# A change to a kernel

A Trainium2 kernel in raw Bass. Each change is traced through the code before it is run; then its result is given, and at the end why.

## The inputs

From the reference program:

~~~python
kernel_name = 'mk_metaformer_d1_conv_nhwc128_r4_08de2f'
~~~

The reference program's inputs, by name, type and shape:

~~~text
x: float32 [16, 56, 56, 32]
L0_conv_w_qkv: float32 [32, 96]
L0_conv_b_qkv: float32 [96]
L0_conv_w_proj: float32 [32, 32]
L0_conv_b_proj: float32 [32]
L0_conv_rel_table: float32 [169, 4]
L0_ffn_router_w: float32 [32, 8]
L0_ffn_router_b: float32 [8]
L0_ffn_expert_w: float32 [8, 32, 32]
L0_ffn_expert_b: float32 [8, 32]
~~~

## The kernel

This version passes the check below. Parts that the changes do not touch are left out, as marked.

~~~python
from contextlib import ExitStack
import numpy as np
import concourse.bass as bass
from concourse import mybir
F32 = mybir.dt.float32
F32R = mybir.dt.float32r
BF16 = mybir.dt.bfloat16
ALU = mybir.AluOpType
ACT = mybir.ActivationFunctionType
AX = mybir.AxisListType.X
IMAGES, SIDE, C = 16, 56, 32
WS, SHIFT, HEADS = 7, 3, 4
D = C // HEADS
SCALE = float(D) ** -0.5
N = WS * WS
E = 8
UNITS = 16
ROWS = 2 * SIDE
A = 4
Q = 16
TOK = A * WS
COLS = Q * N
HALF = COLS // 2
EVEN = N + 1
PAD = 64
SLOT = 32
HN = HEADS * N
GROUPS = 4
LN1_EPS, LN2_EPS = 1e-6, 1e-5
# ... lines 30 to 41 left out
NORM1 = ("load", "norm1_center", "norm1_square", "norm1_scale")
PRE_ORDER = ("keep", "xt", "xt", "prepare", "qk", "qk", "qk", "qk", "place", "v", "v", "ob", "ob", "obt", "obt")
LATE = ("final", "store")
SIDE_TASKS = {
# ... lines 46 to 49 left out
    (4, 0): [("norm2_scale", 0), ("v", 0)], (4, 2): [("v", 1)], (5, 0): [("ob", 0)],
# ... lines 51 to 57 left out
    (14, 1): [("mix", 12), ("norm1_scale", 0)], (14, 2): [("mix", 13)],
    (15, 0): [("mix", 14)], (15, 1): [("mix", 15)], (15, 2): [("mix", 16), ("mix_drain", 1)],
}
class Unit:
# ... lines 62 to 64 left out
    def has_before(self, back):
        return self.number is None or self.number >= back
    def before(self, back):
        return Unit(self.n - back, None, None)
# ... lines 69 to 72 left out
def macro_step(older, post, att, ahead, next_unit):
# ... lines 74 to 79 left out
    for s in range(Q):
        yield "scores", att, s
        yield from side((s, 0))
        unit, q = (att, s + AHEAD) if s + AHEAD < Q else (ahead, s + AHEAD - Q)
# ... lines 84 to 89 left out
        if s % 4 == 0:
            unit = att if s else post
            if unit is not None:
                yield "normalise", unit, (s // 4 - 1) % GROUPS
# ... lines 94 to 96 left out
        if s % 4 == SHIFT_STEP:
            g = (s // 4 + 1) % GROUPS
            if g or ahead is not None:
                yield "shift", att if g else ahead, g
def program(eng):
    unit = [fixed(n) for n in range(UNITS)] + [None, None]
# ... lines 103 to 124 left out
    yield "normalise", unit[UNITS - 1], GROUPS - 1
# ... lines 126 to 134 left out
def shape_constants():
    jj, ii = np.arange(N) // WS, np.arange(N) % WS
    late = lambda t: (t >= WS - SHIFT).astype(int)
    mask = np.zeros((128, 4, PAD), np.float32)
    for kind in range(4):
        for g in range(2):
            region = late(ii) * (kind & 1) + 2 * late(jj) * ((kind >> 1) & g)
            mask[PAD * g:PAD * g + N, kind, :N] = np.where(region[:, None] != region[None, :], -100.0, 0.0)
    shift_sel = np.zeros((128, 4, 2, 2, PAD), np.float32)
    for part in range(2):
        for q in range(4):
            for a in range(A):
                shift_sel[16 * part + 4 * q + a, q, a // 2, a % 2, :N] = 1.0
    z_sel = np.zeros((128, 128), np.float32)
    for h in range(HEADS):
        for s in range(16):
            z_sel[SLOT * h + 16 + s, SLOT * h + s] = 1.0
            z_sel[SLOT * h + 16 + s, SLOT * h + 16 + s] = 1.0
    weight_sel = np.zeros((96, 2, A, 4, C), np.float32)
    for part in range(3):
        for a in range(A):
            for e in range(E):
                weight_sel[32 * part + 8 * a + e, e // 4, a, e % 4, :] = 1.0
    first3 = np.zeros((128, 128), np.float32)
    first3[:3] = 1.0
# ... lines 160 to 169 stand in the diff
def side_by_side(parts, cols):
    whole = np.zeros((128, sum(cols.values())), np.float32)
    c0 = 0
    for name, n in cols.items():
        flat = parts[name].reshape(parts[name].shape[0], n)
        whole[:flat.shape[0], c0:c0 + n] = flat
        c0 += n
    return whole
def laid_out_weights(w_qkv, b_qkv, w_proj, b_proj, router_w, router_b, expert_w, expert_b):
    zeros = lambda *shape: np.zeros(shape, np.float32)
# ... lines 180 to 183 left out
    wr = zeros(A, C, A, E)
    we = expert_w.reshape(2, 4, C, C).transpose(1, 2, 0, 3)
    biases = zeros(A, C, 4)
    eb_raw = zeros(3, A, E, A, C)
# ... lines 188 to 200 left out
    rows = lambda t, n: np.ascontiguousarray(t).reshape(n, -1)
    return side_by_side({
        "wq": rows(wq, 128), "wk": rows(wk, 128), "biases": rows(biases, 128), "wv": rows(wv, 128),
        "w_proj_o": rows(w_proj_o, 128), "w_proj_b": rows(w_proj_b, 128), "wr": rows(wr, 128),
        "rb": np.broadcast_to(router_b, (128, E)), "bv_raw": np.broadcast_to(b_qkv[2 * C:], (3, C)),
        "eb_raw": rows(eb_raw, 96), "we": rows(we, 128),
    }, WEIGHT_COLS)
def metaformer_block(nc, x, weights, rel_table, consts, consts_bf16, out):
    with ExitStack() as ctx:
        def sb(name, shape, dt=F32):
            return ctx.enter_context(nc.sbuf_tensor(name, shape, dt))
        def bank(name):
            return ctx.enter_context(nc.psum_tensor(name, [128, 512], F32))
        weight_tile = sb("weight_tile", [128, sum(WEIGHT_COLS.values())])
        const_tile = sb("const_tile", [128, sum(CONST_COLS.values())])
        const_bf16_tile = sb("const_bf16_tile", [128, sum(CONST_BF16_COLS.values())], BF16)
        part = {}
        for tile, cols in ((weight_tile, WEIGHT_COLS), (const_tile, CONST_COLS), (const_bf16_tile, CONST_BF16_COLS)):
            c0 = 0
            for name, n in cols.items():
                part[name] = tile[:, c0:c0 + n]
# ... lines 222 to 228 stand in the diff
        wv = part["wv"].rearrange("p (g s c) -> p g s c", g=2, s=2)
        w_proj_o = part["w_proj_o"].rearrange("p (g c) -> p g c", g=2)
        w_proj_b = part["w_proj_b"].rearrange("p (b s a c) -> p b s a c", b=2, s=2, a=A)
        wr = part["wr"].rearrange("p (a e) -> p a e", a=A)
        we = part["we"].rearrange("p (s c) -> p s c", s=2)
        biases = part["biases"]
        rb = part["rb"][0:ROWS, :]
        eb_raw, bv_raw = part["eb_raw"][0:96, :], part["bv_raw"][0:3, :]
        rel_raw = sb("rel_raw", [128, WS, WS, HEADS])
        bt = sb("bt", [128, HEADS, 4, PAD])
        eb_rest = sb("eb_rest", [96, 128])
        eb = sb("eb", [96, 3, 128], BF16)
        bv_rest = sb("bv_rest", [3, C])
# ... lines 242 to 248 stand in the diff
        sq = sb("sq", [ROWS, WS, A, C])
        st1 = sb("st1", [ROWS, 5, TOK])
        xt = sb("xt", [128, Q, WS, WS])
        qp, kp = sb("qp", [128, Q, N]), sb("kp", [128, Q, PAD])
        qbd = [sb(f"qbd{i}", [128, Q, HEADS, N]) for i in range(2)]
        kz = [sb(f"kz{i}", [128, Q, A, PAD]) for i in range(2)]
        vb = [sb(f"vb{i}", [128, Q, 2, HEADS, SLOT]) for i in range(2)]
        obs = sb("obs", [128, 8, 2, 2, 2, 16])
        obt = [sb(f"obt{i}", [128, 2, 8, N]) for i in range(2)]
        mx = [sb(f"mx{i}", [2 * N, 2, 4, A]) for i in range(2)]
# ... lines 259 to 262 left out
        rz = [sb(f"rz{i}", [128, 4, 2, N]) for i in range(2)]
        on = sb("on", [128, 2, Q, N])
        ym = sb("ym", [128, WS, ROWS])
        x2, xc2 = sb("x2", [ROWS, WS, A, C]), sb("xc2", [ROWS, WS, A, C])
        yo = sb("yo", [ROWS, A, WS, C])
        st2 = sb("st2", [ROWS, 5, TOK])
        x2t = sb("x2t", [128, COLS])
        logits, pick1, pick2 = (sb(n, [ROWS, TOK, E]) for n in ("logits", "pick1", "pick2"))
        tmp, mixw = sb("tmp", [ROWS, TOK, E]), sb("mixw", [ROWS, TOK, E])
        top = sb("top", [ROWS, 8, TOK])
        w_parts = sb("w_parts", [ROWS, WS, 3, A * E], BF16)
        wt = sb("wt", [96, COLS], BF16)
        x4 = sb("x4", [128, A, COLS])
        zt = sb("zt", [128, A, HALF])
        ps_max, ps_scores, ps_pv, ps_small = bank("ps_max"), bank("ps_scores"), bank("ps_pv"), bank("ps_small")
        ps_pre, ps_acc = bank("ps_pre"), bank("ps_acc")
# ... lines 279 to 294 stand in the diff
        }
        def sem(name):
            return ctx.enter_context(nc.semaphore(name))
        x_loaded = sem("x_loaded")
        x_kept_ready = sem("x_kept_ready")
        out_stored = sem("out_stored")
        sum1 = sem("sum1")
        mean1 = sem("mean1")
# ... lines 303 to 309 stand in the diff
        mean2 = sem("mean2")
# ... lines 311 to 317 stand in the diff
        pre_drained = sem("pre_drained")
        q_placed = sem("q_placed")
        k_placed = sem("k_placed")
        max_filled = sem("max_filled")
        max_taken = sem("max_taken")
        shift_rounded = sem("shift_rounded")
        shift_split = sem("shift_split")
        shift_turned = sem("shift_turned")
        shift_rows_ready = sem("shift_rows_ready")
        scores_filled = sem("scores_filled")
        probs_ready = sem("probs_ready")
# ... lines 329 to 334 stand in the diff
        acc_drained = sem("acc_drained")
        rng_filled = sem("rng_filled")
        rng_drained = sem("rng_drained")
        top2_step = sem("top2_step")
        gap_exp = sem("gap_exp")
        x4_ready = sem("x4_ready")
        mixed = sem("mixed")
        zeroed = sem("zeroed")
        zeroed_even = sem("zeroed_even")
        zeroed_odd = sem("zeroed_odd")
        odd_v_zeroed = sem("odd_v_zeroed")
        consts_loaded = sem("consts_loaded")
# ... lines 347 to 351 left out
        def upto(name, unit, i=None):
            k = per_unit[name]
            return unit.n * k + (k if i is None else i + 1)
        def over(s, n):
            return s.unsqueeze(2).to_broadcast([s.shape[0], s.shape[1], n])
        def pieces(dram, tile, unit):
            view = tile.rearrange("p j k c -> p (j k) c")
            for b in range(2):
                for r0, r1 in ROW_CUTS:
                    for c0, c1 in COL_CUTS:
                        h = (r0 + SHIFT) % SIDE
                        w = (TOK * unit.par + c0 + SHIFT) % SIDE
                        yield (view[SIDE * b + r0:SIDE * b + r1, c0:c1, :],
                               dram[unit.slab * 2 + b, h:h + r1 - r0, w:w + c1 - c0, :])
        def rel_loads():
            line = (2 * WS - 1) * HEADS
            for g in range(2):
                for mj in range(WS):
                    row = PAD * g + mj * WS
# ... lines 371 to 375 left out
        def _(sp):
            def load(v, _):
                if v.has_before(1):
                    sp.wait_ge(centered1, upto("centered1", v.before(1)))
                    sp.wait_ge(x_kept_ready, upto("x_kept_ready", v.before(1)))
                for tile, dram in pieces(x, xin, v):
                    sp.dma_start(tile, dram).then_inc(x_loaded, 16)
            def keep(v, _):
                sp.wait_ge(x_loaded, upto("x_loaded", v))
                if v.has_before(2):
                    sp.wait_ge(rng_drained, upto("rng_drained", v.before(2), 1))
                sp.dma_start(x_kept[v.par].rearrange("p j k c -> p (j k c)"),
                             xin.rearrange("p j k c -> p (j k c)")).then_inc(x_kept_ready, 16)
            def place(v, _):
                sp.wait_ge(pre_drained, upto("pre_drained", v, 5))
                if v.has_before(2):
                    sp.wait_ge(scores_filled, upto("scores_filled", v.before(2)))
# ... lines 393 to 404 left out
            def replicate(w, _):
                sp.wait_ge(rng_drained, upto("rng_drained", w, 3))
                if w.has_before(1):
                    sp.wait_ge(mixed, upto("mixed", w.before(1)))
# ... lines 409 to 411 left out
            def store(w, _):
# ... lines 413 to 426 left out
            sp.wait_ge(out_stored, UNITS * per_unit["out_stored"])
        @block.gpsimd
        def _(pool):
            def norm1_center(v, _):
                pool.wait_ge(mean1, upto("mean1", v))
                if v.has_before(1):
                    pool.wait_ge(pre_filled, upto("pre_filled", v.before(1), 1))
                nc.gpsimd.tensor_tensor(
                    xc1[:, :, :, :], xin.rearrange("p j k c -> p k j c"),
# ... lines 436 to 443 stand in the diff
                nc.gpsimd.tensor_tensor(xc, xc, over(st1[:, 4, :], C), ALU.mult).then_inc(normed1, 1)
            def norm2_center(w, _):
                pool.wait_ge(mean2, upto("mean2", w))
                if w.has_before(1):
                    pool.wait_ge(rng_filled, upto("rng_filled", w.before(1)))
                nc.gpsimd.tensor_tensor(
# ... lines 450 to 457 stand in the diff
                nc.gpsimd.tensor_tensor(xc, xc, over(st2[:, 4, :], C), ALU.mult).then_inc(normed2, 1)
            def normalise(u, g):
                pool.wait_ge(sums_inverted, upto("sums_inverted", u, g))
                pool.wait_ge(pv_drained, upto("pv_drained", u, g))
                if g == 0:
                    if u.has_before(1):
                        pool.wait_ge(projected, upto("projected", u.before(1), 1))
# ... lines 465 to 471 stand in the diff
                if step == "norm1_center":
                    norm1_center(unit, i)
                elif step == "norm1_scale":
                    norm1_scale(unit, i)
                elif step == "norm2_center":
                    norm2_center(unit, i)
                elif step == "norm2_scale":
                    norm2_scale(unit, i)
                elif step == "normalise":
                    normalise(unit, i)
# ... lines 482 to 486 left out
        def _(act):
            def norm1_square(v, _):
                if v.has_before(3):
                    act.wait_ge(sqsum2, upto("sqsum2", v.before(3)))
                else:
                    if v.has_before(1):
                        act.wait_ge(sqsum1, upto("sqsum1", v.before(1)))
                act.wait_ge(centered1, upto("centered1", v))
                nc.scalar.activation(sq[:, :, :, :], xc1[:, :, :, :], ACT.Square).then_inc(squared1, 1)
            def norm2_square(w, _):
                if w.number is None or w.number + 2 < UNITS:
                    act.wait_ge(sqsum1, upto("sqsum1", Unit(w.n + 2, None, None)))
                else:
# ... lines 500 to 505 stand in the diff
                if i == 0:
                    if v.has_before(1):
                        act.wait_ge(pre_filled, upto("pre_filled", v.before(1), 7))
                nc.scalar.copy(xt[:, :, k0:k1, :].rearrange("p q k i -> p k q i"),
                                    ps_pre[:, 0:(k1 - k0) * ROWS].rearrange("p (k q i) -> p k q i", q=Q, i=WS)).then_inc(pre_drained, 1)
            def qk_drain(v, i):
                act.wait_ge(pre_filled, upto("pre_filled", v, 2 + i))
                src = ps_pre[:, 0:HALF].rearrange("p (q n) -> p q n", n=N)
                if i < 2:
                    if v.has_before(1):
                        act.wait_ge(q_placed, upto("q_placed", v.before(1)))
                    ins = nc.scalar.activation(qp[:, 8 * i:8 * i + 8, :], src, ACT.Identity,
                                               bias=biases[:, 3:4], scale=SCALE)
                else:
                    if v.has_before(1):
                        act.wait_ge(k_placed, upto("k_placed", v.before(1)))
                    ins = nc.scalar.activation(kp[:, 8 * (i - 2):8 * (i - 2) + 8, 0:N], src, ACT.Identity,
                                               bias=biases[:, 1:2])
                ins.then_inc(pre_drained, 1)
            def v_drain(v, i):
                act.wait_ge(pre_filled, upto("pre_filled", v, 6 + i))
                if v.has_before(2):
                    act.wait_ge(pv_done, upto("pv_done", v.before(2)))
                if v.number == 1:
                    act.wait_ge(odd_v_zeroed, 2)
                for g in range(2):
                    r = slice(PAD * g, PAD * g + N)
# ... lines 533 to 536 left out
            def ob_drain(v, i):
                act.wait_ge(pre_filled, upto("pre_filled", v, 8 + i))
                if i == 0:
                    if v.has_before(1):
                        act.wait_ge(pre_filled, upto("pre_filled", v.before(1)))
# ... lines 542 to 545 left out
            def obt_drain(v, i):
                act.wait_ge(pre_filled, upto("pre_filled", v, 10 + i))
                if i == 0:
                    if v.has_before(2):
                        act.wait_ge(projected, upto("projected", v.before(2), 1))
                nc.scalar.copy(
                    obt[v.par][:, :, 4 * i:4 * i + 4, :].rearrange("p s i n -> p i s n"),
                    ps_pre[:, :].rearrange("p (i s n) -> p i s n", s=2, n=PAD)[:, :, :, 0:N]).then_inc(pre_drained, 1)
            def shift_drain(u, g):
# ... lines 555 to 557 left out
                else:
                    if u.has_before(1):
                        act.wait_ge(scores_filled, upto("scores_filled", u.before(1), 4 * (g + 2) + 3))
                if u.number == 0 and g == 1:
                    act.wait_ge(zeroed_odd, 1)
                nc.scalar.copy(mr[g % 2][0:32, :], ps_small[0:32, 0:HN // 2].bitcast(BF16)).then_inc(shift_rows_ready, 1)
            def exponentials(u, q):
# ... lines 565 to 567 left out
                else:
                    if u.has_before(1):
                        act.wait_ge(pv_done, upto("pv_done", u.before(1), q + Q - 2))
                nc.scalar.activation(pt[q % 2][:, :, :, :].rearrange("p s h n -> p (s h n)"),
                                          ps_scores[:, 0:2 * HN], ACT.Exp).then_inc(probs_ready, 1)
            def pv_drain(u, g):
                act.wait_ge(pv_done, upto("pv_done", u, 4 * g + 3))
                if g >= 2:
                    act.wait_ge(o_normed, upto("o_normed", u, g - 2))
                else:
# ... lines 578 to 583 stand in the diff
                    if w.has_before(1):
                        act.wait_ge(rng_filled, upto("rng_filled", w.before(1)))
                nc.scalar.activation(
                    ym[:, :, SIDE * b:SIDE * b + SIDE].rearrange("p k (i j) -> p i k j", j=WS),
                    ps_acc[:, 0:HALF].rearrange("p (i k j) -> p i k j", k=WS, j=WS), ACT.Identity,
                    bias=biases[:, 2:3]).then_inc(acc_drained, 1)
            def x2t_drain(w, i):
                act.wait_ge(rng_filled, upto("rng_filled", w, 2 + i))
                if i == 0:
                    if w.has_before(1):
                        act.wait_ge(x4_ready, upto("x4_ready", w.before(1)))
                c0, c1 = (0, 4 * ROWS) if i == 0 else (4 * ROWS, COLS)
                nc.scalar.copy(x2t[:, c0:c1], ps_rng[i][:, 0:c1 - c0]).then_inc(rng_drained, 1)
            def top2_exp(w, _):
                act.wait_ge(top2_step, upto("top2_step", w, GAP_STEP))
                nc.scalar.activation(top[:, 3, :], top[:, 2, :], ACT.Exp).then_inc(gap_exp, 1)
            def wt_drain(w, _):
                act.wait_ge(rng_filled, upto("rng_filled", w, 5))
                nc.scalar.copy(wt[:, :], ps_rng[1][0:96, 0:COLS // 2].bitcast(BF16)).then_inc(rng_drained, 1)
            def mix_drain(w, half):
                act.wait_ge(mixed, upto("mixed", w, 2 * half + 1))
                if half == 0:
                    act.wait_ge(rng_filled, upto("rng_filled", w, 1))
                nc.scalar.copy(ym[:, :, :].rearrange("p k r -> p (k r)")[:, HALF * half:HALF * half + HALF],
                                    ps_acc[:, 0:HALF]).then_inc(acc_drained, 1)
            act.dma_start(const_tile[:, :], consts).then_inc(consts_loaded, 16)
            act.dma_start(weight_tile[:, :], weights).then_inc(weights_loaded, 16)
            act.dma_start(const_bf16_tile[:, :], consts_bf16).then_inc(weights_loaded, 16)
# ... lines 612 to 622 stand in the diff
                    xt_drain(unit, i)
                elif step == "qk":
                    qk_drain(unit, i)
                elif step == "v":
                    v_drain(unit, i)
                elif step == "ob":
                    ob_drain(unit, i)
                elif step == "obt":
                    obt_drain(unit, i)
                elif step == "shift":
# ... lines 633 to 646 left out
                    mix_drain(unit, i)
        @block.vector
        def _(dve):
            def norm1_center(v, _):
                dve.wait_ge(x_loaded, upto("x_loaded", v))
                if v.has_before(1):
                    dve.wait_ge(centered1, upto("centered1", v.before(1)))
                nc.vector.tensor_reduce(st1[:, 0, :], xin.rearrange("p j k c -> p (j k) c"), AX, ALU.add).then_inc(sum1, 1)
                dve.wait_ge(sum1, upto("sum1", v))
                nc.vector.tensor_scalar(st1[:, 1, :], st1[:, 0, :], -1.0 / C, None, ALU.mult).then_inc(mean1, 1)
# ... lines 657 to 666 stand in the diff
                    dve.wait_ge(centered2, upto("centered2", w.before(1)))
                nc.vector.tensor_reduce(st2[:, 0, :], x2[:, :, :, :].rearrange("p k j c -> p (k j) c"), AX, ALU.add).then_inc(sum2, 1)
                dve.wait_ge(sum2, upto("sum2", w))
                nc.vector.tensor_scalar(st2[:, 1, :], st2[:, 0, :], -1.0 / C, None, ALU.mult).then_inc(mean2, 1)
# ... lines 671 to 680 stand in the diff
                    mx[(q // 4) % 2][:, :, q % 4, :],
                    ps_max[0:2 * N, 0:2 * A * EVEN].rearrange("p (s a m) -> p s a m", s=2, a=A)[:, :, :, 0:N], AX, ALU.max).then_inc(max_taken, 1)
            def split(u, g):
                m = mx[g % 2].rearrange("p s q a -> p s (q a)")
                hi, lo = ms[g % 2][:, :, 0, :], ms[g % 2][:, :, 1, :]
                dve.wait_ge(max_taken, upto("max_taken", u, 4 * g + 3))
                if g >= 2:
                    dve.wait_ge(shift_turned, upto("shift_turned", u, g - 2))
                else:
                    if u.has_before(1):
                        dve.wait_ge(shift_turned, upto("shift_turned", u.before(1), g + 2))
                nc.vector.tensor_scalar(hi, m, -1.0, None, ALU.mult).then_inc(shift_rounded, 1)
# ... lines 693 to 707 stand in the diff
                k0, k1 = (0, 4) if i == 0 else (4, 7)
                if i == 0:
                    if w.has_before(1):
                        dve.wait_ge(centered2, upto("centered2", w.before(1)))
                nc.vector.tensor_tensor(
                    x2[:, k0:k1, :, :], ps_rng[i][0:ROWS, 0:(k1 - k0) * 128].rearrange("p (k j c) -> p k j c", j=A, c=C),
                    x_kept[w.par][:, :, k0:k1, :].rearrange("p j k c -> p k j c"), ALU.add).then_inc(rng_drained, 1)
            def router(w, _):
                dve.wait_ge(rng_filled, upto("rng_filled", w, 4))
                nc.vector.tensor_tensor(
                    logits[:, :, :], ps_rng[0][0:ROWS, 0:TOK * E].rearrange("p (t e) -> p t e", e=E),
                    rb[:, :].unsqueeze(1).to_broadcast([ROWS, TOK, E]), ALU.add).then_inc(rng_drained, 1)
# ... lines 720 to 724 left out
            def largest(w, vals, m, r, pick):
                tt, V = nc.vector.tensor_tensor, nc.vector
                link(V.tensor_reduce(top[:, m, :], vals, AX, ALU.max), w)
                link(tt(tmp[:, :, :], vals, over(top[:, m, :], E), ALU.is_equal), w)
                link(tt(tmp[:, :, :], tmp[:, :, :], rank[:, :].unsqueeze(1).to_broadcast([ROWS, TOK, E]), ALU.mult), w)
                link(V.tensor_reduce(top[:, r, :], tmp[:, :, :], AX, ALU.max), w)
                link(tt(pick, tmp[:, :, :], over(top[:, r, :], E), ALU.is_equal), w)
            def top2_pick(w, i):
# ... lines 733 to 736 left out
                else:
                    link(nc.vector.scalar_tensor_tensor(out=logits[:, :, :], in0=pick1[:, :, :], scalar=BELOW_ALL,
                                                        in1=logits[:, :, :], op0=ALU.mult, op1=ALU.add), w)
                    largest(w, logits[:, :, :], 1, 6, pick2[:, :, :])
                    if w.has_before(1):
                        dve.wait_ge(gap_exp, upto("gap_exp", w.before(1)))
                    assert at[0] == GAP_STEP
                    link(nc.vector.tensor_tensor(top[:, 2, :], top[:, 1, :], top[:, 0, :], ALU.subtract), w)
            def top2_weigh(w, i):
                tt, V = nc.vector.tensor_tensor, nc.vector
                if i == 0:
                    dve.wait_ge(gap_exp, upto("gap_exp", w))
                    link(V.tensor_scalar(top[:, 4, :], top[:, 3, :], 1.0, None, ALU.add), w)
                    link(V.reciprocal(top[:, 5, :], top[:, 4, :]), w)
                    link(tt(top[:, 4, :], top[:, 3, :], top[:, 5, :], ALU.mult), w)
                    link(tt(pick1[:, :, :], pick1[:, :, :], over(top[:, 5, :], E), ALU.mult), w)
                    link(tt(pick2[:, :, :], pick2[:, :, :], over(top[:, 4, :], E), ALU.mult), w)
                    link(tt(mixw[:, :, :], pick1[:, :, :], pick2[:, :, :], ALU.add), w)
# ... lines 755 to 758 left out
                if w.has_before(1):
                    dve.wait_ge(rng_filled, upto("rng_filled", w.before(1)))
# ... lines 761 to 765 left out
            def mix(w, i):
                if i == 16:
                    return
                half, eh, a = i // E, i // A % 2, i % A
# ... lines 770 to 774 left out
                elif eh == 0:
                    if w.has_before(1):
                        dve.wait_ge(mixed, upto("mixed", w.before(1), 2))
                tokens = x4[:, a, HALF * half:HALF * half + HALF]
                nc.vector.tensor_tensor(tokens if eh else zt[:, a, :], ps_rng[i % 2][:, 0:HALF], tokens,
                                        ALU.mult).then_inc(rng_drained, 1)
            def final(w, i):
                dve.wait_ge(rng_filled, upto("rng_filled", w, 22 + i))
                k0, k1 = (0, 4) if i == 0 else (4, 7)
                if i == 0:
                    if w.has_before(1):
                        dve.wait_ge(out_stored, upto("out_stored", w.before(1)))
                nc.vector.tensor_tensor(
                    yo[:, :, k0:k1, :].rearrange("p j k c -> p k j c"),
                    ps_rng[i][0:ROWS, 0:(k1 - k0) * 128].rearrange("p (k j c) -> p k j c", j=A, c=C),
                    x2[:, k0:k1, :, :], ALU.add).then_inc(rng_drained, 1)
            V = nc.vector
            def ones(buf):
                for g in range(2):
                    ins = V.memset(buf[PAD * g:PAD * g + N, :, :, :, 16 + D * g:16 + D * g + D].rearrange(
# ... lines 795 to 801 left out
            def prepare():
                dve.wait_ge(weights_loaded, 32)
                dve.wait_ge(consts_loaded, 16)
                chain(V.tensor_scalar(biases[:, 3:4], biases[:, 0:1], SCALE, None, ALU.mult))
# ... lines 806 to 813 left out
                chain(V.tensor_scalar(bv_rows[:, 0, :], bv_parts[:, 0, :], ident[0:3, 0:1], None, ALU.mult))
                chain(V.scalar_tensor_tensor(out=bv_rows[:, 1, :], in0=bv_parts[:, 1, :], scalar=ident[0:3, 1:2],
                                            in1=bv_rows[:, 0, :], op0=ALU.mult, op1=ALU.add))
                chain(V.scalar_tensor_tensor(out=bv_rows[:, 0, :], in0=bv_parts[:, 2, :], scalar=ident[0:3, 2:3],
                                            in1=bv_rows[:, 1, :], op0=ALU.mult, op1=ALU.add))
                chain(V.tensor_copy(bv[0:3, :, :], bv_rows[:, 0, :].unsqueeze(1).to_broadcast([3, Q, C])))
                dve.wait_ge(rel_loaded, 16 * len(rel_list))
                for h in range(HEADS):
                    for kind in range(4):
                        ins = V.tensor_tensor(
                            bt[:, h, kind, 0:N].rearrange("p (j i) -> p j i", j=WS),
                            rel_raw[:, ::-1, ::-1, h].rearrange("p i j -> p j i"),
                            mask[:, kind, 0:N].rearrange("p (j i) -> p j i", j=WS), ALU.add)
# ... lines 827 to 835 left out
            for step, unit, i in program(dve):
                if step == "norm1_center":
                    norm1_center(unit, i)
                elif step == "norm1_scale":
                    norm1_scale(unit, i)
                elif step == "norm2_center":
                    norm2_center(unit, i)
                elif step == "norm2_scale":
                    norm2_scale(unit, i)
                elif step == "prepare" and unit.number == 0:
                    prepare()
                elif step == "place" and unit.number == 0:
                    V.memset(vb[1][:, :, :, :, :], 0.0).then_inc(odd_v_zeroed, 1)
                    dve.wait_ge(odd_v_zeroed, 1)
                    ones(vb[1]).then_inc(odd_v_zeroed, 1)
                elif step == "maximum":
# ... lines 852 to 859 stand in the diff
                    router(unit, i)
                elif step == "top2_pick":
                    top2_pick(unit, i)
                elif step == "top2_weigh":
                    top2_weigh(unit, i)
                elif step == "mix":
                    mix(unit, i)
                elif step == "final":
                    final(unit, i)
        @block.tensor
        def _(pe):
            mm = nc.tensor.matmul
            def xt_turn(v, i):
                if i or v.has_before(1):
                    pe.wait_ge(pre_drained, upto("pre_drained", v, i - 1))
                pe.wait_ge(normed1, upto("normed1", v))
                for k in range(*((0, 4) if i == 0 else (4, 7))):
                    ins = nc.tensor.transpose(ps_pre[:, (k % 4) * ROWS:(k % 4) * ROWS + ROWS],
                                              xc1[:, k, :, :].rearrange("p j c -> p (j c)"), ident[0:ROWS, 0:ROWS])
                ins.then_inc(pre_filled, 1)
            def qk(v, i):
                pe.wait_ge(pre_drained, upto("pre_drained", v, 1 + i))
                b = i % 2
                mm(ps_pre[:, 0:HALF], (wq if i < 2 else wk)[:, :],
                        xt[:, 8 * b:8 * b + 8, :, :].rearrange("p q k i -> p (q k i)"), start=True, stop=True).then_inc(pre_filled, 1)
            def v_products(v, i):
# ... lines 886 to 888 left out
                for q in range(8):
                    keys = xt[:, 8 * i + q, :, :].rearrange("p k i -> p (k i)")
                    for g in range(2):
                        ins = mm(ps_pre[PAD * g:PAD * g + N, 64 * q:64 * q + 64], keys,
# ... lines 893 to 895 left out
            def ob(v, i):
                pe.wait_ge(pre_drained, upto("pre_drained", v, 7 + i))
                for hh in range(2):
                    h = 2 * hh + i
                    for p in range(2):
                        for last_row in range(2):
                            kind = last_row + 2 * (v.par and p)
                            w0, w1 = (WS, WS + 1) if last_row else (0, WS)
                            dst = ps_pre[PAD * hh:PAD * hh + PAD, 256 * p:256 * p + 256].rearrange(
# ... lines 905 to 908 left out
            def ob_turn(v, i):
                pe.wait_ge(pre_drained, upto("pre_drained", v, 9 + i))
                for k in range(4):
                    ins = nc.tensor.transpose(ps_pre[:, 128 * k:128 * k + 128],
                                              obs[:, 4 * i + k, :, :, :, :].rearrange("p b h s t -> p (b h s t)"),
                                              ident[:, :])
                ins.then_inc(pre_filled, 1)
            def max_scores(u, q):
                if q or u.has_before(1):
                    pe.wait_ge(max_taken, upto("max_taken", u, q - 1))
                if q == 0:
                    pe.wait_ge(q_placed, upto("q_placed", u))
                    pe.wait_ge(k_placed, upto("k_placed", u))
                for s in range(2):
                    ins = mm(ps_max[0:2 * N, A * EVEN * s:A * EVEN * s + A * EVEN],
                             qbd[u.par][:, q, 2 * s:2 * s + 2, :].rearrange("p h n -> p (h n)").bitcast(F32R),
                             kz[u.par][:, q, :, 0:EVEN].bitcast(F32R), start=True, stop=True)
                ins.then_inc(max_filled, 1)
# ... lines 927 to 936 stand in the diff
                    ins = nc.tensor.transpose(
                        ps_small[0:32, :].bitcast(BF16)[:, 2 * N * s:2 * N * s + 2 * N],
                        ms[g % 2][:, s, :, :].rearrange("p k r -> p (k r)"), identb[0:2 * N, 0:2 * N])
                ins.then_inc(shift_turned, 1)
            def scores(u, q):
                if q or u.has_before(1):
                    pe.wait_ge(probs_ready, upto("probs_ready", u, q - 1))
                if q % 4 == 0:
                    pe.wait_ge(shift_rows_ready, upto("shift_rows_ready", u, q // 4))
                for p in range(2):
# ... lines 947 to 957 left out
                    c0 = (2 * (q % 4) + p) * N
                    for h in range(HEADS):
                        ins = mm(ps_pv[SLOT * h:SLOT * h + SLOT, c0:c0 + N], vb[u.par][:, q, p, h, :],
                                 pt[q % 2][:, p, h, :], start=True, stop=True)
                ins.then_inc(pv_done, 1)
            def normalise(u, g):
                pe.wait_ge(pv_drained, upto("pv_drained", u, g))
                if g < GROUPS - 1:
                    pe.wait_ge(shift_rows_ready, upto("shift_rows_ready", u, g + 1))
# ... lines 967 to 973 stand in the diff
                if b or w.has_before(1):
                    pe.wait_ge(acc_drained, upto("acc_drained", w, b - 1))
                for hh in range(2):
                    mm(ps_acc[:, 0:HALF], w_proj_b[:, b, hh, :, :].rearrange("p a c -> p (a c)"),
                       obt[w.par][:, hh, :, :].rearrange("p i n -> p (i n)"), start=(hh == 0), stop=False,
                       skip_group_check=True)
                if b == 0:
                    pe.wait_ge(o_normed, upto("o_normed", w))
                for p in range(2):
                    ins = mm(ps_acc[64 * p:64 * p + 64, 0:HALF], w_proj_o[:, :, :].rearrange("p g c -> p (g c)"),
# ... lines 984 to 986 left out
            def turn_back(w, fill, i):
                if fill >= 2 or w.has_before(1):
                    pe.wait_ge(rng_drained, upto("rng_drained", w, fill - 2))
                for k in range(*((0, 4) if i == 0 else (4, 7))):
                    ins = nc.tensor.transpose(ps_rng[i][0:ROWS, (k % 4) * 128:(k % 4) * 128 + 128], ym[:, k, :],
                                              ident[:, :])
# ... lines 993 to 996 left out
            def x2t_turn(w, i):
                pe.wait_ge(rng_drained, upto("rng_drained", w, i))
                pe.wait_ge(normed2, upto("normed2", w))
                for k in range(*((0, 4) if i == 0 else (4, 7))):
                    ins = nc.tensor.transpose(ps_rng[i][:, (k % 4) * ROWS:(k % 4) * ROWS + ROWS],
                                              xc2[:, k, :, :].rearrange("p j c -> p (j c)"), ident[0:ROWS, 0:ROWS])
                ins.then_inc(rng_filled, 1)
            def router(w, _):
                pe.wait_ge(rng_drained, upto("rng_drained", w, 3))
                for k in range(WS):
                    ins = mm(ps_rng[0][0:ROWS, 32 * k:32 * k + 32], x2t[:, ROWS * k:ROWS * k + ROWS],
                             wr[:, :, :].rearrange("p a e -> p (a e)"), start=True, stop=True)
                ins.then_inc(rng_filled, 1)
            def wt_turn(w, _):
                pe.wait_ge(rng_drained, upto("rng_drained", w, 4))
                pe.wait_ge(top2_step, upto("top2_step", w))
                for k in range(WS):
                    ins = nc.tensor.transpose(ps_rng[1][0:96, :].bitcast(BF16)[:, ROWS * k:ROWS * k + ROWS],
                                              w_parts[:, k, :, :].rearrange("p t e -> p (t e)"),
                                              identb[0:ROWS, 0:ROWS])
                ins.then_inc(rng_filled, 1)
            def mix(w, i):
                if i < 16:
                    half, eh, a = i // E, i // A % 2, i % A
                    pe.wait_ge(rng_drained, upto("rng_drained", w, max(4 + i, 5)))
                    mm(ps_rng[i % 2][:, 0:HALF], weight_sel[:, eh, a, :], wt[:, HALF * half:HALF * half + HALF],
# ... lines 1023 to 1026 left out
                if eh == 0:
                    pe.wait_ge(acc_drained, upto("acc_drained", w, 1 + half))
                    for k in range(3):
                        mm(ps_acc[:, 0:HALF], eb[:, k, :], wt[:, HALF * half:HALF * half + HALF],
                           start=(k == 0), stop=False, skip_group_check=True)
                pe.wait_ge(rng_drained, upto("rng_drained", w, 6 + E * half + A * eh + A - 1))
                for a in range(A):
                    tokens = x4[:, a, HALF * half:HALF * half + HALF] if eh else zt[:, a, :]
                    ins = mm(ps_acc[C * a:C * a + C, 0:HALF], we[:, eh, :], tokens, start=False, stop=(eh == 1),
# ... lines 1036 to 1040 left out
            pe.wait_ge(consts_loaded, 16)
            for step, unit, i in program(pe):
# ... lines 1043 to 1062 left out
                elif step == "normalise":
                    normalise(unit, i)
# ... lines 1065 to 1078 left out
def kernel(x, L0_conv_w_qkv, L0_conv_b_qkv, L0_conv_w_proj, L0_conv_b_proj, L0_conv_rel_table,
# ... lines 1080 to 1083 left out
    given = [np.asarray(t) for t in (L0_conv_w_qkv, L0_conv_b_qkv, L0_conv_w_proj, L0_conv_b_proj, L0_ffn_router_w,
                                     L0_ffn_router_b, L0_ffn_expert_w, L0_ffn_expert_b)]
    constants = shape_constants()
    arrays = {
        "x": np.ascontiguousarray(x),
        "weights": laid_out_weights(*given),
        "rel_table": np.ascontiguousarray(np.asarray(L0_conv_rel_table)[::-1]),
        "consts": side_by_side(constants, CONST_COLS),
# ... lines 1092 to 1099 left out
~~~

## The check

Each version is built for the chip and then run in the instruction-level simulator with its race detector on. The run must end, and the outputs must be finite and agree with the reference within bounds. A version can fail by a data race, a semaphore race, a deadlock, NaN or inf, wrong values, a read of memory that it has not written, or a refusal by the build. The simulator fills memory that was never written with NaN and refuses most reads of bytes that still belong to an earlier tile.

## Change 1, to the kernel above

~~~diff
--- before.py
+++ after.py
@@ -160,10 +160,11 @@
     rank = np.tile(np.arange(E, 0, -1, dtype=np.float32), (128, 1))
     return {
         "ident": np.eye(128, dtype=np.float32), "z_sel": z_sel, "mask": mask, "rank": rank,
+        "eps": np.tile(np.array([LN1_EPS, LN2_EPS], np.float32), (128, 1)),
         "identb": np.eye(128, dtype=np.float32), "first3": first3, "shift_sel": shift_sel,
         "weight_sel": weight_sel,
     }
-CONST_COLS = {"ident": 128, "z_sel": 128, "mask": 4 * PAD, "rank": E}
+CONST_COLS = {"ident": 128, "z_sel": 128, "mask": 4 * PAD, "rank": E, "eps": 2}
 CONST_BF16_COLS = {"identb": 128, "first3": 128, "shift_sel": 4 * 2 * 128, "weight_sel": E * 128}
 WEIGHT_COLS = {"wq": 128, "wk": 128, "biases": 4, "wv": 4 * C, "w_proj_o": 2 * C, "w_proj_b": 4 * 128,
                "wr": A * E, "rb": E, "bv_raw": C, "eb_raw": 128, "we": 2 * C}
@@ -222,7 +223,7 @@
                 c0 += n
         ident, z_sel, identb, first3 = part["ident"], part["z_sel"], part["identb"], part["first3"]
         mask = part["mask"].rearrange("p (k n) -> p k n", k=4)
-        rank = part["rank"][0:ROWS, :]
+        rank, eps = part["rank"][0:ROWS, :], part["eps"][0:ROWS, :]
         shift_sel = part["shift_sel"].rearrange("p (q s m) -> p q s m", q=4, s=2)
         weight_sel = part["weight_sel"][0:96, :].rearrange("p (s a m) -> p s a m", s=2, a=A)
         wq, wk = part["wq"], part["wk"]
@@ -242,7 +243,6 @@
         bv_parts = sb("bv_parts", [3, 3, C], BF16)
         bv_rows = sb("bv_rows", [3, 2, C])
         bv = sb("bv", [128, Q, C], BF16)
-        minus_half = sb("minus_half", [ROWS, TOK])
         xin = sb("xin", [ROWS, A, WS, C])
         x_kept = [sb(f"x_kept{i}", [ROWS, A, WS, C]) for i in range(2)]
         xc1 = sb("xc1", [ROWS, WS, A, C])
@@ -279,16 +279,16 @@
         ps_rng = [bank(f"ps_rng{i}") for i in range(2)]
         per_unit = {
             "x_loaded": 16 * TRANSFERS, "x_kept_ready": 16, "out_stored": 16 * TRANSFERS,
-            "sum1": 1, "mean1": 1, "centered1": 1, "squared1": 1, "sqsum1": 1, "var1": 1,
+            "sum1": 1, "mean1": 1, "centered1": 1, "squared1": 1, "sqsum1": 1, "logvar1": 1,
             "rstd1": 1, "normed1": 1,
-            "sum2": 1, "mean2": 1, "centered2": 1, "squared2": 1, "sqsum2": 1, "var2": 1,
+            "sum2": 1, "mean2": 1, "centered2": 1, "squared2": 1, "sqsum2": 1, "logvar2": 1,
             "rstd2": 1, "normed2": 1,
             "pre_filled": PRE_FILLS, "pre_drained": PRE_FILLS,
             "q_placed": 16 * A * HEADS, "k_placed": 16 * A,
             "max_filled": Q, "max_taken": Q, "shift_rounded": GROUPS, "shift_split": GROUPS,
             "shift_turned": GROUPS, "shift_rows_ready": GROUPS,
             "scores_filled": Q, "probs_ready": Q, "pv_done": Q, "pv_drained": GROUPS,
-            "sums_spread": GROUPS, "sums_inverted": GROUPS, "o_normed": GROUPS,
+            "sums_spread": GROUPS, "sums_logged": GROUPS, "sums_inverted": GROUPS, "o_normed": GROUPS,
             "projected": 2, "acc_drained": ACC_FILLS,
             "rng_filled": RNG_FILLS, "rng_drained": RNG_FILLS,
             "top2_step": TOP2_STEPS, "gap_exp": 1, "x4_ready": 16 * 4 * A, "mixed": 4,
@@ -303,7 +303,7 @@
         centered1 = sem("centered1")
         squared1 = sem("squared1")
         sqsum1 = sem("sqsum1")
-        var1 = sem("var1")
+        logvar1 = sem("logvar1")
         rstd1 = sem("rstd1")
         normed1 = sem("normed1")
         sum2 = sem("sum2")
@@ -311,7 +311,7 @@
         centered2 = sem("centered2")
         squared2 = sem("squared2")
         sqsum2 = sem("sqsum2")
-        var2 = sem("var2")
+        logvar2 = sem("logvar2")
         rstd2 = sem("rstd2")
         normed2 = sem("normed2")
         pre_filled = sem("pre_filled")
@@ -329,6 +329,7 @@
         pv_done = sem("pv_done")
         pv_drained = sem("pv_drained")
         sums_spread = sem("sums_spread")
+        sums_logged = sem("sums_logged")
         sums_inverted = sem("sums_inverted")
         o_normed = sem("o_normed")
         projected = sem("projected")
@@ -436,8 +437,6 @@
                     st1[:, 1, :].rearrange("p (j k) -> p k j", j=A).unsqueeze(3).to_broadcast([ROWS, WS, A, C]),
                     ALU.add).then_inc(centered1, 1)
             def norm1_scale(v, _):
-                pool.wait_ge(var1, upto("var1", v))
-                nc.gpsimd.tensor_tensor(st1[:, 4, :], st1[:, 3, :], minus_half[:, :], ALU.pow).then_inc(rstd1, 1)
                 pool.wait_ge(rstd1, upto("rstd1", v))
                 pool.wait_ge(squared1, upto("squared1", v))
                 xc = xc1[:, :, :, :].rearrange("p k j c -> p (k j) c")
@@ -450,8 +449,6 @@
                     xc2[:, :, :, :].rearrange("p k j c -> p (k j) c"),
                     x2[:, :, :, :].rearrange("p k j c -> p (k j) c"), over(st2[:, 1, :], C), ALU.add).then_inc(centered2, 1)
             def norm2_scale(w, _):
-                pool.wait_ge(var2, upto("var2", w))
-                nc.gpsimd.tensor_tensor(st2[:, 4, :], st2[:, 3, :], minus_half[:, :], ALU.pow).then_inc(rstd2, 1)
                 pool.wait_ge(rstd2, upto("rstd2", w))
                 pool.wait_ge(squared2, upto("squared2", w))
                 xc = xc2[:, :, :, :].rearrange("p k j c -> p (k j) c")
@@ -465,7 +462,6 @@
                 nc.gpsimd.tensor_tensor(
                     on[:, :, 4 * g:4 * g + 4, :], oe[g % 2].rearrange("p q s n -> p s q n"),
                     rz[g % 2].rearrange("p q s n -> p s q n"), ALU.mult).then_inc(o_normed, 1)
-            nc.gpsimd.memset(minus_half[:, :], -0.5)
             nc.gpsimd.memset(qbd[0][:, :, :, :], 0.0)
             nc.gpsimd.memset(kz[0][:, :, :, :], 0.0).then_inc(zeroed_even, 1)
             for step, unit, i in program(pool):
@@ -500,6 +496,22 @@
                     act.wait_ge(sqsum2, upto("sqsum2", w.before(1)))
                 act.wait_ge(centered2, upto("centered2", w))
                 nc.scalar.activation(sq[:, :, :, :], xc2[:, :, :, :], ACT.Square).then_inc(squared2, 1)
+            def norm1_scale(v, _):
+                act.wait_ge(sqsum1, upto("sqsum1", v))
+                nc.scalar.activation(st1[:, 3, :], st1[:, 2, :], ACT.Ln, bias=eps[:, 0:1],
+                                     scale=1.0 / C).then_inc(logvar1, 1)
+                act.wait_ge(logvar1, upto("logvar1", v))
+                if v.has_before(1):
+                    act.wait_ge(normed1, upto("normed1", v.before(1)))
+                nc.scalar.activation(st1[:, 4, :], st1[:, 3, :], ACT.Exp, scale=-0.5).then_inc(rstd1, 1)
+            def norm2_scale(w, _):
+                act.wait_ge(sqsum2, upto("sqsum2", w))
+                nc.scalar.activation(st2[:, 3, :], st2[:, 2, :], ACT.Ln, bias=eps[:, 1:2],
+                                     scale=1.0 / C).then_inc(logvar2, 1)
+                act.wait_ge(logvar2, upto("logvar2", w))
+                if w.has_before(1):
+                    act.wait_ge(normed2, upto("normed2", w.before(1)))
+                nc.scalar.activation(st2[:, 4, :], st2[:, 3, :], ACT.Exp, scale=-0.5).then_inc(rstd2, 1)
             def xt_drain(v, i):
                 act.wait_ge(pre_filled, upto("pre_filled", v, i))
                 k0, k1 = (0, 4) if i == 0 else (4, 7)
@@ -578,6 +590,17 @@
                     if u.has_before(1):
                         act.wait_ge(o_normed, upto("o_normed", u.before(1), g + 2))
                 nc.scalar.copy(oe[g % 2][:, :, :, :].rearrange("p q s n -> p (q s n)"), ps_pv[:, 0:HALF]).then_inc(pv_drained, 1)
+            def normalise(u, g):
+                act.wait_ge(sums_spread, upto("sums_spread", u, g))
+                if g >= 2:
+                    act.wait_ge(o_normed, upto("o_normed", u, g - 2))
+                else:
+                    if u.has_before(1):
+                        act.wait_ge(o_normed, upto("o_normed", u.before(1), g + 2))
+                inverse = rz[g % 2][:, :, :, :].rearrange("p q s n -> p (q s n)")
+                nc.scalar.activation(inverse, ps_small[:, 0:HALF], ACT.Ln).then_inc(sums_logged, 1)
+                act.wait_ge(sums_logged, upto("sums_logged", u, g))
+                nc.scalar.activation(inverse, inverse, ACT.Exp, scale=-1.0).then_inc(sums_inverted, 1)
             def y_drain(w, b):
                 act.wait_ge(projected, upto("projected", w, b))
                 if b == 0:
@@ -612,11 +635,18 @@
             act.wait_ge(rel_zeroed, 1)
             for dst, src in rel_list:
                 act.dma_start(dst, src).then_inc(rel_loaded, 16)
+            act.wait_ge(consts_loaded, 16)
             for step, unit, i in program(act):
                 if step == "norm1_square":
                     norm1_square(unit, i)
                 elif step == "norm2_square":
                     norm2_square(unit, i)
+                elif step == "norm1_scale":
+                    norm1_scale(unit, i)
+                elif step == "norm2_scale":
+                    norm2_scale(unit, i)
+                elif step == "normalise":
+                    normalise(unit, i)
                 elif step == "prepare" and unit.number == 0:
                     act.wait_ge(weights_ready, 1)
                 elif step == "xt":
@@ -657,10 +687,8 @@
             def norm1_scale(v, _):
                 dve.wait_ge(squared1, upto("squared1", v))
                 if v.has_before(1):
-                    dve.wait_ge(normed1, upto("normed1", v.before(1)))
+                    dve.wait_ge(logvar1, upto("logvar1", v.before(1)))
                 nc.vector.tensor_reduce(st1[:, 2, :], sq[:, :, :, :].rearrange("p k j c -> p (k j) c"), AX, ALU.add).then_inc(sqsum1, 1)
-                dve.wait_ge(sqsum1, upto("sqsum1", v))
-                nc.vector.tensor_scalar(st1[:, 3, :], st1[:, 2, :], 1.0 / C, LN1_EPS, ALU.mult, ALU.add).then_inc(var1, 1)
             def norm2_center(w, _):
                 dve.wait_ge(rng_drained, upto("rng_drained", w, 1))
                 if w.has_before(1):
@@ -671,10 +699,8 @@
             def norm2_scale(w, _):
                 dve.wait_ge(squared2, upto("squared2", w))
                 if w.has_before(1):
-                    dve.wait_ge(normed2, upto("normed2", w.before(1)))
+                    dve.wait_ge(logvar2, upto("logvar2", w.before(1)))
                 nc.vector.tensor_reduce(st2[:, 2, :], sq[:, :, :, :].rearrange("p k j c -> p (k j) c"), AX, ALU.add).then_inc(sqsum2, 1)
-                dve.wait_ge(sqsum2, upto("sqsum2", w))
-                nc.vector.tensor_scalar(st2[:, 3, :], st2[:, 2, :], 1.0 / C, LN2_EPS, ALU.mult, ALU.add).then_inc(var2, 1)
             def maximum(u, q):
                 dve.wait_ge(max_filled, upto("max_filled", u, q))
                 nc.vector.tensor_reduce(
@@ -693,15 +719,6 @@
                 dve.wait_ge(shift_rounded, upto("shift_rounded", u, g))
                 nc.vector.scalar_tensor_tensor(out=lo, in0=m, scalar=-1.0, in1=hi, op0=ALU.mult,
                                                     op1=ALU.subtract).then_inc(shift_split, 1)
-            def normalise(u, g):
-                dve.wait_ge(sums_spread, upto("sums_spread", u, g))
-                if g >= 2:
-                    dve.wait_ge(o_normed, upto("o_normed", u, g - 2))
-                else:
-                    if u.has_before(1):
-                        dve.wait_ge(o_normed, upto("o_normed", u.before(1), g + 2))
-                nc.vector.reciprocal(rz[g % 2][:, :, :, :].rearrange("p q s n -> p (q s n)"),
-                                          ps_small[:, 0:HALF]).then_inc(sums_inverted, 1)
             def residual(w, i):
                 dve.wait_ge(rng_filled, upto("rng_filled", w, i))
                 dve.wait_ge(x_kept_ready, upto("x_kept_ready", w))
@@ -852,8 +869,6 @@
                     maximum(unit, i)
                 elif step == "split":
                     split(unit, i)
-                elif step == "normalise":
-                    normalise(unit, i)
                 elif step == "back":
                     residual(unit, i)
                 elif step == "router":
@@ -927,10 +942,10 @@
             def shift_turn(u, g):
                 pe.wait_ge(shift_split, upto("shift_split", u, g))
                 if g >= 2:
-                    pe.wait_ge(sums_inverted, upto("sums_inverted", u, g - 2))
+                    pe.wait_ge(sums_logged, upto("sums_logged", u, g - 2))
                 else:
                     if u.has_before(1):
-                        pe.wait_ge(sums_inverted, upto("sums_inverted", u.before(1), g + 2))
+                        pe.wait_ge(sums_logged, upto("sums_logged", u.before(1), g + 2))
                 if g or u.has_before(1):
                     pe.wait_ge(shift_rows_ready, upto("shift_rows_ready", u, g - 1))
                 for s in range(2):
@@ -967,7 +982,7 @@
                 elif u.number != UNITS - 1:
                     pe.wait_ge(shift_rows_ready, upto("shift_rows_ready", Unit(u.n + 1, None, None), 0))
                 if g or u.has_before(1):
-                    pe.wait_ge(sums_inverted, upto("sums_inverted", u, g - 1))
+                    pe.wait_ge(sums_logged, upto("sums_logged", u, g - 1))
                 mm(ps_small[:, 0:HALF], z_sel[:, :], oe[g % 2][:, :, :, :].rearrange("p q s n -> p (q s n)"),
                         start=True, stop=True).then_inc(sums_spread, 1)
             def y(w, b):
~~~

### Trace

1. The hunks, in order.
- `shape_constants` gains `"eps"` [128, 2]; `CONST_COLS` gains `"eps": 2`.
- `eps = part["eps"][0:ROWS, :]` is a [112, 2] view of `const_tile`.
- `minus_half` is dropped from the buffers.
- `per_unit` and the semaphores: `var1`/`var2` become `logvar1`/`logvar2` (1 per unit), and `sums_logged` is new (4 per unit).
- gpsimd: two `pow` instructions, their `var` waits and the `minus_half` memset go.
- scalar: new `norm1_scale` and `norm2_scale` (Ln, then Exp, on rows 3 and 4 of `st1`/`st2`), and new `normalise` (Ln from `ps_small` to `rz`, then Exp in place); a `consts_loaded` wait and three dispatch arms.
- vector: the two `tensor_scalar` and the `reciprocal` go; the reduces now wait on `logvar`; the `normalise` arm goes.
- tensor: `shift_turn` and `normalise` wait on `sums_logged` instead of `sums_inverted`.

2. Constants and layout. `np.tile([LN1_EPS, LN2_EPS], (128, 1))` has shape (128, 2), and `side_by_side` reshapes it to (128, 2). `CONST_COLS` sums to 128+128+256+8+2 = 522, and both `const_tile` and the host packing take their width from it. `eps` is last, so no other view moves. Column 0 is 1e-6 for the first norm and column 1 is 1e-5 for the second; `eps[:, 0:1]` and `eps[:, 1:2]` match. The line that declares the DRAM shape of `consts` is left out. SBUF shrinks: 8 bytes come and 28*4 = 112 go.

3. Who writes `eps` before the first Ln? `act.dma_start(const_tile[:, :], consts).then_inc(consts_loaded, 16)` does, and `act.wait_ge(consts_loaded, 16)` stands before the `program(act)` loop. The one transfer increments by 16 and the wait asks for the full 16, which the Trainium skill's DMA page names as the only value that means all data landed. This closes for unit 0, whose `norm1_scale` may come before `prepare`.

4. Operands. The Ln has `st1[:, 2, :]` as input, [112, 28] fp32, with a [112, 1] fp32 bias on the same partitions and scale 1/32. The `normalise` Ln reads PSUM [128, 392] fp32, 1568 bytes, within one bank, and writes SBUF. ScalarE may read PSUM. Exp and Square without a bias argument are already in use. The operands are legal.

5. Arithmetic. `out = func(scale*in + bias)` gives ln(sum/32 + eps), then exp(-0.5*ln) = (var+eps)^-0.5, which is what the `pow` gave. For the sums, exp(-ln z) = 1/z. Can z be zero or garbage on some partition? `z_sel` sends row `SLOT*h+16+s` to columns `SLOT*h+s` and `SLOT*h+16+s`, for s 0..15 and h 0..3, so all 128 outputs are filled. Those source rows come from the ones columns `16 + D*g` to `+D`: 16..23 for g=0 and 24..31 for g=1. They are sums of exponentials, and a zero would already have made the reciprocal infinite. Two table functions in fp32 add errors far below a visible level.

6. `st1` rows, first trips. Unit 0: ACT waits `sqsum1` >= 1, Ln increments `logvar1` to 1, ACT waits >= 1, Exp increments `rstd1` to 1. The same-engine read after write on row 3 is covered by the wait. Pool waits `rstd1` >= 1, multiplies, and `normed1` becomes 1. Unit 1: DVE waits `logvar1` >= 1 before it rewrites row 2, which the Ln of unit 0 read. The old wait on `normed1` also protected row 4, but DVE no longer writes rows 3 or 4. ACT waits `normed1` >= 1 before Exp rewrites row 4. Good.

7. Can the Ln of unit 1 overwrite row 3 while the Exp of unit 0 reads it? There is no `rstd1` wait on ACT. The Ln needs `sqsum1` >= 2, hence `squared1` >= 2, hence `centered1` >= 2. Pool issues `norm1_center(1)` after `norm1_scale(0)`, whose `pool.wait_ge(rstd1, ...)` has passed. So the Exp is complete. The second norm has the same chain through `centered2` and `rstd2`. Unit 15 has the same values shifted: `logvar1` 15 before the reduce, 16 before the Exp.

8. `ps_small`, in a middle unit. `shift_turn(u, 2)` waits `sums_logged` >= 4n+1, so the Ln of group 0 has finished reading. The `normalise` of group 0 is yielded at s=4, and shift 2 at s=4+SHIFT_STEP. Is the group-1 sum possibly in the bank then? It is yielded at s=8, and its PE arm waits `shift_rows_ready(u, 2)`, the ACT copy of shift 2. `shift_turn(u, 0)` waits `sums_logged(u-1, 2)`, and shift 0 is yielded after the s=12 normalise, group 2. Group 3 comes at s=0 of the next step, with PE waiting for `shift_rows_ready(n+1, 0)`; shift 1 then waits `sums_logged(u-1, 3)`. The Exp reads `rz`, not PSUM, so releasing the bank at `sums_logged` is sound. Two engines in the bank are always ordered.

9. `rz` and `oe`. Ln(g) writes `rz[g % 2]` after `o_normed(g-2)`, or `o_normed(u-1, g+2)` for g<2, so Pool has finished with the slot, and that implies the older Exp is complete too. The in-place Exp waits `sums_logged(u, g)`: 4n+g+1. Pool waits `sums_inverted`, which is now incremented by the Exp, so it never sees the logarithm. `oe[g % 2]` is rewritten after `o_normed(g-2)`, which follows the PE read through `sums_spread` and `sums_inverted`. Closed.

10. Does ACT, now holding the sums, deadlock? ACT `normalise(u, 0)` waits `sums_spread` 4n+1. PE needs `pv_drained(u, 0)`, `shift_rows_ready(u, 1)` and `sums_logged` 4n. Shift 1 is yielded at s=SHIFT_STEP, before s=4. `sums_logged` 4n belongs to the previous group. `pv_drained` is from ACT's `pv_drain`, which must lie earlier in ACT's order. The yield of that step and its arm are left out (84 to 89, 94 to 96, 633 to 646). If that arm were keyed on "normalise", the new arm would shadow it; nothing printed shows so. PE itself must have issued `pv_done` 4g+3 before its `normalise`, so a "pv" step precedes it in the common order. `o_normed(g-2)` is from an earlier Pool step.

11. The norm steps in order: `NORM1` has square before scale, so ACT issues Square first. DVE reduces in the scale step, ACT then logs, and Pool then multiplies. Each wait names the same step on an upstream engine or an earlier step. (4, 0) holds `norm2_scale`; DVE's reduce there waits `squared2` from an earlier ACT step and `logvar2` from the unit before. No cycle appears.

12. Waits removed from DVE. Its `sums_spread` and `o_normed` waits guarded only `rz` and `ps_small`. `mx` is rewritten and read by DVE alone, ordered by its own `max_taken` and `shift_rounded` waits, and `ms` has its own `shift_turned` wait. `sq` is rewritten by ACT after `sqsum1` or `sqsum2`, still incremented by the reduces. The `minus_half` memset carried no increment, and its two readers are gone.

13. Semaphores. `sums_logged`, `logvar1` and `logvar2` each have ACT as the only incrementer, once per group or unit, and every step passes through its wait before the next increment. No wait can be met by a different increment.

14. The riskiest new access is the in-place Exp on `rz`, with the early release of `ps_small`; `act.wait_ge(sums_logged, upto("sums_logged", u, g))` closes the first, and the Exp taking its input from `rz` closes the second. The residual risk is the unprinted dispatch arm of `pv_drain`. The forecast is a pass.

Verdict before the run: it passes the check (chance of passing: 88 in 100).

### Result

The version passed the check.

## Why change 1 passed

A near version failed with a data race:

~~~text
RaceCondition: Single-core race (core 0)
READ(const_tile) without proper synchronization with prior op WRITE(const_tile) that updates consts_loaded to 16, but this READ only waited on consts_loaded >= 0. The prior op is SDMA packets on HWDGE queue of Activation (qActDynamicHW) engines 0,1,2,3,4,5,6,7,8,9,10,11,12,13,14,15 (#0 on engine 0).
Prior Instruction I-967 : ACT DMACopy out=[dt.float32@const_tile_set:[[522, 128], [1, 522]]] in=[dt.float32@consts_set:[[522, 128], [1, 522]]] queue=qActDynamicHW mode=Copy oob_is_err=True cce_op=AluOpType.bypass single_packet=False ant_dge_precooked=True  update:S[consts_loaded]+=16
[cut]
~~~

From that version to this one:

~~~diff
--- before.py
+++ after.py
@@ -636,4 +636,5 @@
             for dst, src in rel_list:
                 act.dma_start(dst, src).then_inc(rel_loaded, 16)
+            act.wait_ge(consts_loaded, 16)
             for step, unit, i in program(act):
                 if step == "norm1_square":
~~~

The change makes ScalarE read `const_tile` early. The new Ln activations of the two norms take `eps[:, 0:1]` and `eps[:, 1:2]` as bias, where the passing kernel had `LN1_EPS` and `LN2_EPS` as immediates of a VectorE `tensor_scalar`. The tile is filled by `act.dma_start(const_tile[:, :], consts).then_inc(consts_loaded, 16)`. Issue on the same engine's queue does not mean that the data has landed. The Trainium skill's DMA page says that only the full 16 shows this.

`act.wait_ge(consts_loaded, 16)`, placed before `program(act)`, supplies that order. The near version differs by that line alone. Its message names I-967, the load of 128 rows of 522 elements, and a read that "only waited on consts_loaded >= 0". The reader is cut off; it is likely unit 0's `norm1_scale` Ln, whose own wait is on `sqsum1`. ScalarE's `weights_ready` wait belongs to `prepare`, and the printed norm-1 chain does not pass through it.

The remaining reuse is ordered too. `ps_small` is released by `sums_logged`, after the Ln, its only reader in the new `normalise`. The in-place Exp waits for that same count, and Pool waits for `sums_inverted`, which the Exp increments. The `st1` and `st2` rows are held by `logvar`, `rstd` and `normed`.

On a chip. No chip run of this version is shown, and a pass in the simulator leaves that open.

The trace in hindsight. The forecast was right. Step 3 decided it: it paired the `eps` read with the 16 increments of the load and with the wait before the loop, and the near version's race confirms that this wait is needed. Step 14 ranked the in-place Exp on `rz` as riskiest; no run shown tests that access by removing its wait.

Step 6 is loose in "DVE no longer writes rows 3 or 4", which suggests that it once wrote both: before the change DVE wrote row 3 only, and row 4 was written by Pool's `pow`. The conclusion stands, since the Exp waits for `normed1` of the unit before.

Step 10 rested on left-out lines for the place and the dispatch of `pv_drain`. The pass settles that doubt, and the one in step 2 about the declared shape of `consts`.

To carry over. When an immediate is replaced by a bias operand in a DMA-loaded constant tile, check that the reading engine waits for the load's full increment, or for a later signal of an engine that has waited for it, before its first use, even if the reading engine issued the load.
